# A change to a kernel

A Trainium2 kernel in Tile for eight cores. Each change is traced through the code before it is run; then its result is given, and at the end why.

## The inputs

From the reference program:

~~~python
kernel_name = 'mk_audio_tower_d1_tok_audfeat2048_r4_aa2db9'
~~~

The reference program's inputs, by name, type and shape, before any split over the cores:

~~~text
x: bfloat16 [64, 750, 1]
L0_tok_W: bfloat16 [512, 128]
L0_tok_b: bfloat16 [512]
L0_attn_Wq: bfloat16 [512, 512]
L0_attn_Wk: bfloat16 [512, 512]
L0_attn_Wv: bfloat16 [512, 512]
L0_attn_Wo: bfloat16 [512, 512]
L0_ffn_w_gate_up: bfloat16 [4096, 512]
L0_ffn_w_down: bfloat16 [512, 2048]
~~~

## The kernel

This version passes the check below.

~~~python
import math
import ml_dtypes
import numpy as np
import concourse.bass as bass
from concourse import mybir
from concourse.libnrt import get_dma_mask_from_physical, logical_to_physical_core_id
BF = mybir.dt.bfloat16
F32 = mybir.dt.float32
ACTF = mybir.ActivationFunctionType
ALU = mybir.AluOpType
AX = mybir.AxisListType
ET = mybir.EngineType
NB, NT, D, H, DH = 8, 10, 512, 16, 32
TOK = NB * NT
SR = 104
def input_shard_spec():
    return {
        "x": (("core_a", "core_b", "hbm"), None, None),
        "L0_ffn_w_down": (None, ("core_b", "hbm")),
    }
class Cols:
    def __init__(self):
        self.n, self.parts = 0, []
    def add(self, a):
        full = np.zeros((128, a.shape[1]), np.float32)
        full[: a.shape[0]] = a
        self.parts.append(full)
        s = slice(self.n, self.n + a.shape[1])
        self.n += a.shape[1]
        return s
    def data(self):
        return np.concatenate(self.parts, 1)
def _tables():
    inv = 1.0 / 10000.0 ** (np.arange(0, DH, 2, dtype=np.float64) / DH)
    ang = np.arange(NT, dtype=np.float64)[:, None] * inv[None, :]
    cos = np.concatenate([np.cos(ang), np.cos(ang)], 1).T
    sin = np.concatenate([np.sin(ang), -np.sin(ang)], 1).T
    sc = 1.0 / math.sqrt(DH)
    row_h = np.full(128, -1)
    row_q = np.zeros(128, int)
    for hh in range(2):
        for h in range(4):
            for q in range(NT):
                row_h[hh * 64 + h * NT + q] = hh * 4 + h
                row_q[hh * 64 + h * NT + q] = q
    k = np.arange(NT)
    f, b, s = Cols(), Cols(), Cols()
    C = {}
    C["ropeq"] = f.add(np.tile(np.concatenate([cos, sin], 1) * sc, (4, 1)))
    C["ropek"] = f.add(np.tile(np.concatenate([cos, sin], 1), (4, 1)))
    C["same"] = b.add(((row_h[:SR, None] == row_h[None, :SR]) & (row_h[:SR, None] >= 0)).astype(float))
    C["tieb"] = s.add(np.tile(-4e-6 * k, NB)[None, :])
    sel = np.zeros((NT, SR))
    for p in range(SR):
        if row_h[p] >= 0:
            sel[row_q[p], p] = 1.0
    C["sel"] = s.add(sel)
    caus = np.where(k[None, :] <= np.arange(NT)[:, None], 0.0, -1e30)
    C["caus"] = s.add(np.tile(caus, (1, NB)))
    near = np.abs(np.arange(NT)[:, None] - k[None, :]) <= 1
    C["apart"] = s.add(
        np.concatenate([np.tile(np.where(near == w, caus, -1e30), (1, NB)) for w in (True, False)], 1)
    )
    bm = np.zeros((TOK, TOK))
    for p in range(TOK):
        bm[p, p // NT * NT : p // NT * NT + NT] = 1.0
    C["bmask"] = b.add(bm)
    return C, f.data(), b.data()[:SR], s.data()[:NT]
def kernel(tc, ins, outs):
    with (
        tc.sbuf_pool(name="sb", bufs=1) as sb,
        tc.psum_pool(name="ps", bufs=1) as ps,
        tc.manual_schedule(engines={ET.PE, ET.Activation, ET.DVE, ET.Pool, ET.SP}),
    ):
        _body(tc, ins, outs, sb, ps)
def _body(tc, ins, outs, sb, ps):
    nc = tc.nc
    G = [list(range(8))]
    QN = 4
    NI = 2048 // QN // 128
    NP = QN - 1
    SH = TOK // 2
    C, fnp, bnp, snp = _tables()
    ftab_d = nc.inline_tensor(fnp, name="ftab")
    stab_d = nc.inline_tensor(snp.astype(ml_dtypes.bfloat16), name="stab")
    btab_d = nc.inline_tensor(bnp.astype(ml_dtypes.bfloat16), name="btab")
    pat = sb.tile([TOK, 128], BF, name="pat")
    xa = ins["x"][:, :, :]
    zeros = sb.tile([128, 512], BF, name="zeros")
    nc.vector.memset(zeros[:], 0.0)
    bcol = sb.tile([128, 4], BF, name="bcol")
    nc.scalar.dma_start(out=bcol[:], in_=ins["L0_tok_b"][:].rearrange("(c p) -> p c", p=128))
    nc.gpsimd.dma_start(out=pat[:], in_=bass.AP(xa.tensor, 0, [[750, NB], [64, NT], [1, 128]]))
    identt = sb.tile([128, 128], BF, name="identt")
    nc.gpsimd.memset(identt[:], 0.0)
    nc.gpsimd.affine_select(
        out=identt[:], in_=identt[:], compare_op=ALU.not_equal, fill=1.0, base=0, pattern=[[-1, 128]], channel_multiplier=1
    )
    ident = identt[:]
    ftab = sb.tile([128, fnp.shape[1]], F32, name="ftab_s")
    nc.gpsimd.dma_start(out=ftab[:], in_=ftab_d[:, :])
    def load_T(name, src):
        rows, cols = src.shape
        t = sb.tile([128, cols // 128, rows], BF, name=name)
        nc.sync.dma_start_transpose(out=t[:], in_=src)
        return t
    def load(name, src):
        t = sb.tile([128, src.shape[0] // 128, src.shape[1]], BF, name=name)
        nc.scalar.dma_start(out=t[:], in_=src.rearrange("(r p) i -> p r i", p=128))
        return t
    wtok = load_T("wtok", ins["L0_tok_W"][:, :])
    wq1n = load("wq1n", ins["L0_attn_Wq"][256:512, :])
    wq = [load_T("wq0", ins["L0_attn_Wq"][0:256, :]), sb.tile([128, 4, 256], BF, name="wq1")]
    wk = [load_T(f"wk{a}", ins["L0_attn_Wk"][a * 256 : a * 256 + 256, :]) for a in range(2)]
    won = sb.tile([128, 4, D], BF, name="won")
    for r in range(2):
        nc.sync.dma_start(
            out=won[:, 2 * r : 2 * r + 2],
            in_=ins["L0_attn_Wo"][256 * r : 256 * r + 256, :].rearrange("(r p) i -> p r i", p=128),
        )
    wv = load_T("wv", ins["L0_attn_Wv"][:, :])
    wgu = ins["L0_ffn_w_gate_up"]
    wg = sb.tile([128, 4, NI * 128], BF, name="wg")
    wu = sb.tile([128, 4, NI * 128], BF, name="wu")
    wdn = sb.tile([128, 4, NI * 128], BF, name="wdn")
    wdr = ins["L0_ffn_w_down"][:, :].rearrange("(r p) i -> p r i", p=128)
    def load_wd(hf):
        nc.sync.dma_start(out=wdn[:, 2 * hf : 2 * hf + 2], in_=wdr[:, 2 * hf : 2 * hf + 2])
    for arm in tc.SwitchCoreId([ET.SP], n=256):
        g0 = arm.logical % QN * (NI * 128)
        load_wd(0)
        load_wd(1)
        nc.sync.dma_start_transpose(out=wg[:], in_=wgu[g0 : g0 + NI * 128, :])
        nc.sync.dma_start_transpose(out=wu[:], in_=wgu[2048 + g0 : 2048 + g0 + NI * 128, :])
    ones = sb.tile([128, 128], BF, name="ones")
    nc.vector.memset(ones[:], 1.0)
    eps = sb.tile([128, 1], F32, name="eps")
    nc.vector.memset(eps[:], 1e-5)
    c80 = sb.tile([128, 1], F32, name="c80")
    nc.vector.memset(c80[:], 80.0)
    neg1 = sb.tile([128, NB], F32, name="neg1")
    nc.vector.memset(neg1[:], -1.0)
    tiny = sb.tile([1, 2], F32, name="tiny")
    nc.vector.memset(tiny[:], 0.0)
    nc.scalar.preload_act_table_set("natural_log_exp_and_others")
    negd = sb.tile([128, 1], BF, name="negd")
    nc.vector.memset(negd[:], -1.0 / D)
    qb = [sb.tile([128, 2, NB, 4, NT], BF, name=f"qb{a}") for a in range(2)]
    every = sb.tile([SH, 2, 2, 8, 256], BF, name="every")
    for a in range(2):
        nc.gpsimd.memset(qb[a][:], 0.0)
    stab = sb.tile([NT, snp.shape[1]], BF, name="stab_s")
    nc.gpsimd.dma_start(out=stab[:], in_=stab_d[:, :])
    btab = sb.tile([SR, bnp.shape[1]], BF, name="btab_s")
    bmask = btab[0:TOK, C["bmask"]]
    tieb = stab[0:1, C["tieb"]]
    xp = sb.tile([128, NP, 4, TOK], BF, name="xp")
    rsp = sb.tile([128, NP, TOK], F32, name="rsp")
    yp = sb.tile([NP * SH, 2, 2, 256], BF, name="yp")
    sel3 = sb.tile([NP * SH, SH], BF, name="sel3")
    nc.gpsimd.tensor_tensor(sel3[:], ident[0 : NP * SH, 0:SH], ident[0 : NP * SH, SH : 2 * SH], ALU.add)
    nc.gpsimd.tensor_tensor(sel3[:], sel3[:], ident[0 : NP * SH, 2 * SH : 3 * SH], ALU.add)
    nc.gpsimd.dma_start(out=btab[:], in_=btab_d[:, :])
    def acc4(name):
        return ps.tile([128, 2, 2, TOK], F32, name=name, tag="mm", bufs=4)
    r0 = ps.tile([TOK, D], F32, name="r0", tag="r", bufs=1)
    def warm(n, cols=320):
        for _ in range(n):
            nc.tensor.matmul(r0[:, 0:cols], lhsT=zeros[:, 0:TOK], rhs=zeros[:, 0:cols], start=True, stop=True)
    wqt = [ps.tile([128, 2, 256], BF, name=f"wqt{i}", tag="mm", bufs=4) for i in range(2)]
    qa, ka = [acc4("q0"), acc4("q1")], [acc4("k0"), acc4("k1")]
    warm(9)
    pt_ps = ps.tile([128, TOK], BF, name="pt_ps", tag="sm", bufs=2)
    nc.tensor.transpose(pt_ps[:], pat[:], ident[0:TOK, 0:TOK])
    warm(1)
    ws = [sb.tile([128, 1], F32, name=f"ws{i}") for i in range(2)]
    wjunk = sb.tile([128, 256], BF, name="wjunk")
    nc.scalar.activation(wjunk[:], wtok[:, 0, 0:256], ACTF.Copy, accum_out=ws[0][:])
    nc.vector.tensor_reduce(out=ws[1][:], in_=wtok[:, 0, 256:512], axis=AX.X, op=ALU.add)
    pT = sb.tile([128, TOK], BF, name="pT")
    nc.scalar.copy(pT[:], pt_ps[:])
    wneg = sb.tile([128, 128], BF, name="wneg")
    nc.vector.scalar_tensor_tensor(
        wneg[:], ws[0][:].broadcast_to([128, 128]), ws[1][:], negd[:].broadcast_to([128, 128]), ALU.add, ALU.mult
    )
    bs_ps = ps.tile([128, 4], F32, name="bs_ps", tag="sm", bufs=2)
    nc.tensor.matmul(bs_ps[:], lhsT=ones[:], rhs=bcol[:], start=True, stop=True)
    bs = sb.tile([128, 1], F32, name="bs")
    nc.vector.tensor_reduce(out=bs[:], in_=bs_ps[:], axis=AX.X, op=ALU.add)
    bcc = sb.tile([128, 4], F32, name="bcc")
    nc.vector.scalar_tensor_tensor(bcc[:], bs[:].broadcast_to([128, 4]), -1.0 / D, bcol[:], ALU.mult, ALU.add)
    def token_T(accs, stop):
        for m in range(4):
            nc.tensor.matmul(
                accs[m // 2][:, m % 2, :],
                lhsT=wtok[:, 0, m * 128 : (m + 1) * 128],
                rhs=pT[:],
                start=(m % 2 == 0),
                stop=False,
                skip_group_check=True,
            )
        for acc in accs:
            nc.tensor.matmul(
                acc[:],
                lhsT=wneg[:],
                rhs=pT[:].unsqueeze(1).broadcast_to([128, 2, TOK]),
                start=False,
                stop=stop,
                skip_group_check=True,
            )
    def rstd(sq, name):
        ss = ps.tile([128, TOK], F32, name=name + "_ss", tag="sm", bufs=2)
        for c in range(4):
            nc.tensor.matmul(ss[:], lhsT=ones[:], rhs=sq[:, c, :], start=(c == 0), stop=(c == 3))
        lv = sb.tile([128, TOK], F32, name=name + "_lv")
        nc.scalar.activation(lv[:], ss[:], ACTF.Ln, scale=1.0 / D, bias=eps[:])
        rs = sb.tile([128, TOK], F32, name=name + "_rs")
        nc.scalar.activation(rs[:], lv[:], ACTF.Exp, scale=-0.5)
        return rs, lv
    hT = [ps.tile([128, 2, TOK], F32, name=f"hT{i}", tag=("h", "sm")[i], bufs=(1, 2)[i]) for i in range(2)]
    token_T(hT, True)
    sq1 = sb.tile([128, 4, TOK], BF, name="sq1")
    xT = sb.tile([128, 4, TOK], BF, name="xT")
    vcopy, scopy = nc.vector.tensor_copy, nc.scalar.copy
    for i in range(2):
        s_ = slice(2 * i, 2 * i + 2)
        nc.vector.tensor_tensor(
            xT[:, s_], hT[i][:], bcc[:, s_].unsqueeze(2).broadcast_to([128, 2, TOK]), ALU.add
        )
    nc.scalar.activation(sq1[:, 0:2], xT[:, 0:2], ACTF.Square)
    nc.vector.tensor_tensor(sq1[:, 2:4], xT[:, 2:4], xT[:, 2:4], ALU.mult)
    for i in range(2):
        for c in range(2):
            for r in range(2):
                n = 2 * i + c
                nc.tensor.transpose(
                    wqt[i][:, c, r * 128 : (r + 1) * 128], wq1n[:, r, n * 128 : (n + 1) * 128], ident
                )
    scopy(wq[1][:, 0:2], wqt[0][:])
    rs1, _ = rstd(sq1, "l1")
    perm = sb.tile([128, 128], BF, name="perm")
    for h in range(2):
        nc.gpsimd.tensor_copy(
            perm[:].rearrange("p (h t d) -> p h t d", t=2, d=16)[:, :, h, :],
            ident.rearrange("p (h t d) -> p h t d", t=2, d=16)[:, :, 1 - h, :],
        )
    def proj(acc, w):
        for m in range(2):
            for c in range(4):
                nc.tensor.matmul(
                    acc[:, 0, m, :], lhsT=w[:, c, m * 128 : m * 128 + 128], rhs=xT[:, c, :], start=(c == 0), stop=(c == 3)
                )
    def rope_tab(eng, tab):
        t = sb.tile([128, 2, NB, NT], F32, name=tab + "_t")
        eng.tensor_tensor(
            t[:],
            ftab[:, C[tab]].rearrange("p (i q) -> p i q", i=2).unsqueeze(2).broadcast_to([128, 2, NB, NT]),
            rs1[:].rearrange("p (b q) -> p b q", b=NB).unsqueeze(1).broadcast_to([128, 2, NB, NT]),
            ALU.mult,
        )
        return t[:].rearrange("p i b q -> p i (b q)").unsqueeze(2).broadcast_to([128, 2, 2, TOK])
    def rope_mul(src, tb, name, eng=nc.vector):
        t = sb.tile([128, 2, 2, TOK], BF, name=name)
        eng.tensor_tensor(t[:], src.unsqueeze(1).broadcast_to([128, 2, 2, TOK]), tb, ALU.mult)
        return t
    def rope_add(acc, t, ps_=slice(0, 128)):
        for i, l_ in enumerate((ident, perm[:])):
            nc.tensor.matmul(acc, lhsT=l_[:, ps_], rhs=t[:, i], start=(i == 0), stop=(i == 1))
    def spread(a, src, copy, gs_):
        for g in gs_:
            gs = slice(32 * g, 32 * g + 32)
            copy(
                qb[a][gs].rearrange("p m b h q -> p (m b) h q")[:, :, g, :],
                src[gs].rearrange("p m (b q) -> p (m b) q", q=NT),
            )
    kT = [sb.tile([128, 2, NB, NT], BF, name=f"kT{a}") for a in range(2)]
    def keys(a, copy):
        copy(kT[a][:].rearrange("p m b q -> p m (b q)"), ka[a][:, 1])
    proj(qa[0], wq[0])
    vcopy(wq[1][:, 2:4], wqt[1][:])
    ropeq = rope_tab(nc.vector, "ropeq")
    ropek = rope_tab(nc.vector, "ropek")
    t0 = rope_mul(qa[0][:, 0], ropeq, "qt0")
    proj(qa[1], wq[1])
    q1s = sb.tile([128, 2, TOK], F32, name="q1s")
    scopy(q1s[:], qa[1][:, 0])
    t1 = rope_mul(q1s[:], ropeq, "qt1", nc.gpsimd)
    proj(ka[0], wk[0])
    proj(ka[1], wk[1])
    rope_add(qa[0][:, 1], t0)
    spread(0, qa[0][:, 1], scopy, range(4))
    t = rope_mul(ka[0][:, 0], ropek, "kt0")
    q1b = ps.tile([128, 2, TOK], F32, name="q1b", tag="h", bufs=1)
    rope_add(ka[0][:, 1], t)
    rope_add(qa[1][0:96, 1], t1, slice(0, 96))
    rope_add(q1b[96:128], t1, slice(96, 128))
    t = rope_mul(ka[1][:, 0], ropek, "kt1")
    keys(0, vcopy)
    spread(1, qa[1][:, 1], scopy, (0, 1, 2))
    spread(1, q1b[:], vcopy, (3,))
    rc1 = sb.tile([TOK, 1], F32, name="rc1")
    nc.scalar.dma_start(out=rc1[:], in_=rs1[0:1, :])
    sel = stab[0:NT, C["sel"]]
    caus = stab[0:NT, C["caus"]]
    bd = sb.tile([128, 4, 128], BF, name="bd")
    bneg = sb.tile([1, 1], F32, name="bneg")
    nc.gpsimd.tensor_scalar(bneg[:], bs[0:1, :], -1.0 / D, None, ALU.mult)
    same = sb.tile([SR, SR], F32, name="same")
    nc.gpsimd.tensor_copy(same[:], btab[0:SR, C["same"]])
    nc.gpsimd.tensor_tensor(
        bd[:],
        ident.unsqueeze(1).broadcast_to([128, 4, 128]),
        bcc[:].unsqueeze(2).broadcast_to([128, 4, 128]),
        ALU.mult,
    )
    scs = [ps.tile([SR, NB, NT], F32, name=f"sc{a}", tag="sm", bufs=2) for a in range(2)]
    for a in range(2):
        nc.tensor.matmul(
            scs[a][:].rearrange("p b k -> p (b k)"), lhsT=sel, rhs=caus, start=True, stop=False, skip_group_check=True
        )
    apart = [ps.tile([SR, 2, NB, NT], F32, name=f"xn{a}", tag="mm", bufs=4) for a in range(2)]
    for a in range(2):
        nc.tensor.matmul(
            apart[a][:].rearrange("p t b k -> p (t b k)"),
            lhsT=sel,
            rhs=stab[0:NT, C["apart"]],
            start=True,
            stop=False,
            skip_group_check=True,
        )
    nident = sb.tile([128, 128], BF, name="nident")
    nc.gpsimd.tensor_scalar(nident[:], ident, -1.0, None, ALU.mult)
    rope_add(ka[1][:, 1], t)
    keys(1, vcopy)
    def scores(a):
        for m in range(2):
            for b in range(NB):
                nc.tensor.matmul(
                    scs[a][m * 64 : m * 64 + 40, b, :],
                    lhsT=qb[a][:, m, b].rearrange("p h q -> p (h q)"),
                    rhs=kT[a][:, m, b, :],
                    start=False,
                    stop=(m == 1 and b == NB - 1),
                    skip_group_check=True,
                )
    def scores_apart(a):
        for m in range(2):
            for b in range(NB):
                nc.tensor.matmul(
                    apart[a][m * 64 : m * 64 + 40, :, b, :],
                    lhsT=qb[a][:, m, b].rearrange("p h q -> p (h q)"),
                    rhs=kT[a][:, m, b, :].unsqueeze(1).broadcast_to([128, 2, NT]),
                    start=False,
                    stop=(m == 1 and b == NB - 1),
                    skip_group_check=True,
                )
    scores(0)
    scores_apart(0)
    woc = sb.tile([128, 4, D], BF, name="woc")
    wt = []
    wmp = ps.tile([128, 4], F32, name="wmp", tag="h", bufs=1)
    def wo_turn(c, rs_=range(4)):
        if rs_[0] == 0:
            wt.append(ps.tile([128, D], BF, name=f"wt{c}", tag="mm", bufs=4))
        for r in rs_:
            nc.tensor.transpose(wt[c][:, r * 128 : (r + 1) * 128], won[:, r, c * 128 : (c + 1) * 128], ident)
    scores(1)
    scores_apart(1)
    wo_turn(0)
    wo_turn(1)
    for c in range(4):
        for r in range(4):
            nc.tensor.matmul(
                wmp[:, c : c + 1], lhsT=won[:, r, c * 128 : (c + 1) * 128], rhs=negd[:], start=(r == 0), stop=(r == 3)
            )
    def bc8(t):
        return t[:].unsqueeze(2).broadcast_to([SR, NB, NT])
    def two(shape, name, dt=F32):
        return [sb.tile(shape, dt, name=f"{name}{a}") for a in range(2)]
    SM, FU = [SR, NB], [SR, NB, NT]
    def top_of(src, name):
        t = sb.tile(SM, F32, name=name)
        nc.vector.tensor_reduce(out=t[:], in_=src, axis=AX.X, op=ALU.max)
        return t
    def total_of(src, name):
        t = sb.tile(SM, F32, name=name)
        nc.vector.tensor_reduce(out=t[:], in_=src, axis=AX.X, op=ALU.add)
        return t
    def inverse_of(src, name):
        t = sb.tile(SM, F32, name=name)
        nc.vector.reciprocal(t[:], src[:])
        return t
    e1, m1, m2, x2d = two(FU, "e1"), [None, None], [None, None], [None, None]
    eb, ez = two(FU, "eb"), two(FU, "ez")
    def less_top(a):
        s = sb.tile(FU, F32, name=f"as{a}")
        nc.vector.tensor_tensor(s[:], scs[a][:], bc8(m1[a]), ALU.subtract)
        nc.scalar.activation(e1[a][:], s[:], ACTF.Exp)
    def apart_less_top(a):
        x2d[a] = sb.tile([SR, 2, NB, NT], F32, name=f"xs{a}")
        nc.vector.tensor_tensor(
            x2d[a][:],
            apart[a][:],
            m2[a][:].unsqueeze(1).unsqueeze(3).broadcast_to([SR, 2, NB, NT]),
            ALU.subtract,
        )
        nc.scalar.activation(eb[a][:], x2d[a][:, 0], ACTF.Exp)
        c = sb.tile(FU, F32, name=f"cl{a}")
        nc.scalar.activation(c[:], x2d[a][:, 1], ACTF.Relu, scale=-1.0, bias=c80[0:SR, :])
        nc.scalar.activation(ez[a][:], c[:], ACTF.Exp, scale=-1.0, bias=c80[0:SR, :])
    m1[0] = top_of(scs[0][:], "m10")
    less_top(0)
    m1[1] = top_of(scs[1][:], "m11")
    m2[0] = top_of(apart[0][:, 0], "m20")
    less_top(1)
    apart_less_top(0)
    d1, r1 = [None, None], [None, None]
    d1[0] = total_of(e1[0][:], "d10")
    m2[1] = top_of(apart[1][:, 0], "m21")
    d1[1] = total_of(e1[1][:], "d11")
    r1[0] = inverse_of(d1[0], "r10")
    nc.gpsimd.remote_dma_hostgen_rebase()
    v = sb.tile([TOK, D], BF, name="v")
    v_ps = ps.tile([TOK, D], F32, name="v_ps", tag="r", bufs=1)
    def values(cs):
        for c in cs:
            nc.tensor.matmul(v_ps[:], lhsT=xT[:, c, :], rhs=wv[:, c, :], start=(c == 0), stop=(c == 3))
    def col_sum(a, p):
        tsf = tss[a][:].rearrange("p b k -> p (b k)")
        nc.tensor.matmul(tsf, lhsT=same[:], rhs=p[:].rearrange("p b k -> p (b k)"), start=False, stop=True)
        values(((), (1, 2, 3))[a])
    tss = [ps.tile(FU, F32, name=f"ts{a}", tag="sm", bufs=2) for a in range(2)]
    for a in range(2):
        nc.tensor.matmul(
            tss[a][:].rearrange("p b k -> p (b k)"), lhsT=ones[0:1, 0:SR], rhs=tieb, start=True, stop=False
        )
    values((0,))
    p1 = two(FU, "p1")
    def scale(a):
        nc.vector.tensor_tensor(p1[a][:], e1[a][:], bc8(r1[a]), ALU.mult)
        col_sum(a, p1[a])
    r1[1] = inverse_of(d1[1], "r11")
    scale(0)
    scale(1)
    apart_less_top(1)
    wh, ebn = two(FU, "wh"), two(FU, "ebn")
    bmr = sb.tile([TOK, TOK], BF, name="bmr")
    def join(a, eng):
        d2 = total_of(eb[a][:], f"d2{a}")
        w = sb.tile(FU, F32, name=f"w{a}")
        eng.tensor_tensor(w[:], ez[a][:], bc8(d2), ALU.add)
        nc.gpsimd.tensor_tensor(w[:], w[:], neg1[0:SR, :].unsqueeze(2).broadcast_to(FU), ALU.pow)
        nc.gpsimd.tensor_tensor(wh[a][:], ez[a][:], w[:], ALU.mult)
        r2 = inverse_of(d2, f"r2{a}")
        return lambda: nc.gpsimd.tensor_tensor(ebn[a][:], eb[a][:], bc8(r2), ALU.mult)
    norm0 = join(0, nc.vector)
    wo_turn(2)
    wo_turn(3)
    wmn = sb.tile([128, 4], F32, name="wmn")
    nc.scalar.copy(wmn[:], wmp[:])
    woneg = sb.tile([128, 4], BF, name="woneg")
    nc.scalar.copy(woneg[:], wmp[:])
    def wo_out(c):
        nc.scalar.activation(woc[:, c, :], wt[c][:], ACTF.Identity, bias=wmn[:, c : c + 1])
    for c in range(3):
        wo_out(c)
    nc.gpsimd.tensor_copy(rsp[0:1, 0, 0:1], p1[0][0:1, 0, 0:1])
    at = [ps.tile([128, 2, TOK], F32, name="at0", tag="mm", bufs=4)]
    h2 = [ps.tile([128, 2, TOK], F32, name=f"h2{i}", tag=("h", "mm")[i], bufs=(1, 4)[i]) for i in range(2)]
    token_T(h2, False)
    for m in range(4):
        nc.tensor.matmul(
            h2[m // 2][:, m % 2, :], lhsT=bd[:, m, :], rhs=ones[:, 0:TOK], start=False, stop=False, skip_group_check=True
        )
    wd = sb.tile([128, NI, D], BF, name="wd")
    wdt = [None, None]
    wdt[0] = ps.tile([128, 2, D], BF, name="wdt0", tag="mm", bufs=4)
    at.append(ps.tile([128, 1, TOK], F32, name="at1", tag="mm", bufs=4))
    wdt[1] = ps.tile([128, 2, D], BF, name="wdt1", tag="r", bufs=1)
    def wd_out(i, t):
        (nc.scalar.copy if i else nc.vector.tensor_copy)(wd[:, 2 * i + t], wdt[i][:, t])
    def wd_turn(i, rs_=range(4)):
        for r in rs_:
            for t in range(2):
                c = 2 * i + t
                nc.tensor.transpose(
                    wdt[i][:, t, r * 128 : (r + 1) * 128], wdn[:, r, c * 128 : (c + 1) * 128], ident
                )
    wd_turn(0, (0, 1))
    hot, hw, hwb = two(FU, "hot"), two(FU, "hw"), two(FU, "hwb", BF)
    def is_top(a):
        mx = top_of(tss[a][:], f"hm{a}")
        nc.vector.tensor_tensor(hot[a][:], tss[a][:], bc8(mx), ALU.is_ge)
    is_top(0)
    norm1 = join(1, nc.vector)
    norm0()
    norm1()
    is_top(1)
    nc.scalar.copy(v[:], v_ps[:])
    aT = sb.tile([128, 4, TOK], BF, name="aT")
    bm = bmr[:].unsqueeze(1).broadcast_to([TOK, 4, TOK]).rearrange("p h (b q) -> p h b q", b=NB)
    tp = [ps.tile([TOK, SR], F32, name=f"tp{a}", tag="sm", bufs=2) for a in range(2)]
    tps = [sb.tile([TOK, SR], BF, name=f"tps{a}") for a in range(2)]
    def turn(a, p):
        for i, (l_, r_) in enumerate(((hwb[a], ident), (p, nident[:]))):
            nc.tensor.matmul(
                tp[a][:], lhsT=l_[:].rearrange("p b k -> p (b k)"), rhs=r_[0:SR, 0:SR], start=(i == 0), stop=(i == 1)
            )
        if a == 0:
            wd_turn(0, (2, 3))
    bh = [None, None]
    for a in range(2):
        nc.vector.tensor_tensor(hw[a][:], hot[a][:], wh[a][:], ALU.mult)
        nc.scalar.copy(hwb[a][:], hw[a][:])
    for a in range(2):
        bh[a] = top_of(hw[a][:], f"bh{a}")
    nc.vector.tensor_scalar(bmr[:], bmask, rc1[:], None, ALU.mult)
    for a in range(2):
        p = sb.tile(FU, BF, name=f"p2{a}")
        nc.vector.scalar_tensor_tensor(p[:], bc8(bh[a]), -1.0, ebn[a][:], ALU.add, ALU.mult)
        turn(a, p)
    wd_turn(1, (0, 1, 3))
    nc.vector.tensor_copy(tps[0][:], tp[0][:])
    nc.scalar.copy(tps[1][:], tp[1][:])
    wo_out(3)
    at.append(ps.tile([128, 1, TOK], F32, name="at2", tag="sm", bufs=2))
    for m in range(4):
        a, mm, ai = m // 2, m % 2, max(m - 1, 0)
        pb = sb.tile([TOK, 4, NB, NT], BF, name=f"pb{m}")
        src = tps[a][:, mm * 64 : mm * 64 + 40].rearrange("p (h q) -> p h q", h=4)
        nc.vector.tensor_tensor(pb[:], src.unsqueeze(2).broadcast_to([TOK, 4, NB, NT]), bm, ALU.mult)
        for g in range(4):
            h = m * 4 + g
            nc.tensor.matmul(
                at[ai][32 * g : 32 * g + 32, mm if m < 2 else 0, :],
                lhsT=v[:, 32 * h : 32 * h + 32],
                rhs=pb[:, g].rearrange("p b q -> p (b q)"),
                start=True,
                stop=True,
            )
        if m == 1:
            wd_turn(1, (2,))
        if m:
            nc.scalar.copy((aT[:, 0:2], aT[:, 2:3], aT[:, 3:4])[ai], at[ai][:])
    for t in range(2):
        wd_out(0, t)
    for c in range(4):
        for m in range(4):
            nc.tensor.matmul(
                h2[m // 2][:, m % 2, :],
                lhsT=woc[:, c, m * 128 : (m + 1) * 128],
                rhs=aT[:, c, :],
                start=False,
                stop=(m % 2 == 1 and c == 3),
                skip_group_check=True,
            )
    mn = ps.tile([1, TOK], F32, name="mn", tag="sm", bufs=2)
    nc.tensor.matmul(mn[:], lhsT=wneg[:, 0:1], rhs=pT[:], start=True, stop=False)
    for c in range(4):
        nc.tensor.matmul(mn[:], lhsT=woneg[:, c : c + 1], rhs=aT[:, c, :], start=False, stop=(c == 3))
    x2 = sb.tile([128, 4, TOK], BF, name="x2")
    sq2 = sb.tile([128, 4, TOK], BF, name="sq2")
    nc.scalar.copy(x2[:, 0:2], h2[0][:])
    nc.vector.tensor_copy(x2[:, 2:4], h2[1][:])
    nc.scalar.activation(sq2[:, 0:2], h2[0][:], ACTF.Square)
    nc.vector.tensor_tensor(sq2[:, 2:4], x2[:, 2:4], x2[:, 2:4], ALU.mult)
    wd_out(1, 0)
    mrow = sb.tile([1, TOK], F32, name="mrow")
    nc.vector.tensor_scalar(mrow[:], mn[:], bneg[:], -1.0, ALU.add, ALU.mult)
    mean = sb.tile([SH, 2], F32, name="mean")
    for s in range(2):
        nc.sync.dma_start(out=mean[:, s : s + 1], in_=mrow[0:1, s * SH : s * SH + SH])
    def gate_up(w, acc, x, t0, n):
        for t in range(n):
            for c in range(4):
                nc.tensor.matmul(
                    acc[:, t],
                    lhsT=w[:, c, (t0 + t) * 128 : (t0 + t + 1) * 128],
                    rhs=x(c),
                    start=(c == 0),
                    stop=(c == 3),
                )
    def act_in(gp, rs, n, cols, name):
        gs = sb.tile([128, n, cols], F32, name=name + "_gs")
        nc.vector.tensor_tensor(gs[:], gp[:], rs.unsqueeze(1).broadcast_to([128, n, cols]), ALU.mult)
        sg = sb.tile([128, n, cols], F32, name=name + "_sg")
        nc.scalar.activation(sg[:], gs[:], ACTF.Silu)
        return sg
    def act_out(sg, up, n, cols, name):
        hh = sb.tile([128, n, cols], BF, name=name + "_hh")
        nc.vector.tensor_tensor(hh[:], sg[:], up[:], ALU.mult)
        return hh
    with tc.collective(replica_groups=G, shared_outs=[xp[:], rsp[:], yp[:], every[:]], sems=13) as cc:
        s_r, s_l, *s_p = cc.sems
        s_x, s_y, s_g = s_p[:NP], s_p[NP : NP + 4], s_p[NP + 4 :]
        def arms():
            for arm in tc.SwitchCoreId([ET.Pool], n=256):
                src = int(arm) % 128
                def to(lg, arm=arm, src=src):
                    dst = logical_to_physical_core_id(lg, arm.node_id_4)
                    return dst, get_dma_mask_from_physical(src, dst), get_dma_mask_from_physical(dst, src)
                yield arm, arm.logical, to
        sent = {}
        def send(arm, to, out, in_, sem):
            dst, mask, _ = to
            cc.remote_dma(
                out, in_, remote_sem=sem, pid=dst % 8, routing_id=arm.pa.rid, dma_engine_mask=mask, local_sem=s_l
            )
            sent[int(arm)] = sent.get(int(arm), 0) + ones_in(mask)
        def ones_in(m):
            return bin(m).count("1")
        QE = 16
        for arm, lg, to in arms():
            for j in range(NP):
                assert ones_in(to(lg ^ (j + 1))[2]) == QE
                send(arm, to(lg ^ (j + 1)), xp[:, j], x2[:], s_x[j])
        gp = ps.tile([128, NI, TOK], F32, name="gp", tag="mm", bufs=4)
        up = ps.tile([128, NI, TOK], F32, name="up", tag="h", bufs=1)
        gate_up(wg, gp, lambda c: x2[:, c, :], 0, 2)
        rs2, lv2 = rstd(sq2, "l2")
        std2 = sb.tile([128, TOK], F32, name="std2")
        nc.scalar.activation(std2[:], lv2[:], ACTF.Exp, scale=0.5)
        rc2 = sb.tile([SH, 2], F32, name="rc2")
        for s in range(2):
            nc.sync.dma_start(out=rc2[:, s : s + 1], in_=rs2[0:1, s * SH : s * SH + SH])
        nc.scalar.preload_act_table_set("silu_and_others")
        gate_up(wg, gp[:, 2:4], lambda c: x2[:, c, :], 2, 2)
        gate_up(wu, up, lambda c: x2[:, c, :], 0, NI)
        for arm, lg, to in arms():
            for j in range(NP):
                send(arm, to(lg ^ (j + 1)), rsp[:, j], rs2[:], s_r)
        x2s = sb.tile([128, 4, TOK], F32, name="x2s")
        nc.gpsimd.tensor_tensor(x2s[:], x2[:], std2[:].unsqueeze(1).broadcast_to([128, 4, TOK]), ALU.mult)
        cc.wait_inc(s_r, NP * QE, acquire=[rsp[:]])
        sg = act_in(gp, rs2[:], NI, TOK, "own")
        wd_out(1, 1)
        PC = NP * TOK
        gq = [ps.tile([128, 2, PC], F32, name=f"gq{i}", tag="mm", bufs=4) for i in range(NI // 2)]
        for j in range(NP):
            cc.wait_inc(s_x[j], QE, acquire=[xp[:, j]])
            for i, js in (((0, (0,)), (1, (0,))), (), ((0, (1, 2)), (1, (1, 2))))[j]:
                for jj in js:
                    gate_up(wg, gq[i][:, :, jj * TOK : (jj + 1) * TOK], lambda c: xp[:, jj, c, :], 2 * i, 2)
        gs = [sb.tile([128, NI, NP, SH], F32, name=f"gs{s}") for s in range(2)]
        sgq = [sb.tile([128, NI, NP, SH], F32, name=f"sgq{s}") for s in range(2)]
        hq = [[sb.tile([128, 2, NP * SH], BF, name=f"hq{s}{i}") for i in range(2)] for s in range(2)]
        uq = [ps.tile([128, NI, NP * SH], F32, name=f"uq{s}", tag="mm", bufs=4) for s in range(2)]
        def gate_in(i, s):
            ts = slice(s * SH, s * SH + SH)
            nc.vector.tensor_tensor(
                gs[s][:, 2 * i : 2 * i + 2],
                gq[i][:].rearrange("p t (j s q) -> p t j s q", j=NP, s=2)[:, :, :, s],
                rsp[:, :, ts].unsqueeze(1).broadcast_to([128, 2, NP, SH]),
                ALU.mult,
            )
        for s in range(2):
            ts = slice(s * SH, s * SH + SH)
            for i in range(NI // 2):
                gate_in(i, s)
            nc.scalar.activation(sgq[s][:], gs[s][:], ACTF.Silu)
            gate_up(wu, uq[s], lambda c: xp[:, :, c, ts], 0, NI)
        for s in range(2):
            for i in range(NI // 2):
                ts = slice(2 * i, 2 * i + 2)
                nc.vector.tensor_tensor(
                    hq[s][i][:], sgq[s][:, ts].rearrange("p t j q -> p t (j q)"), uq[s][:, ts], ALU.mult
                )
            if s == 0:
                hh = act_out(sg, up, NI, TOK, "own")
        of = outs[0][:, :, :].rearrange("b n d -> (b n) d").rearrange("(r p) d -> p r d", r=8)
        pieces = [(s, f) for f in range(2) for s in range(2)]
        z = sb.tile([128, 4, TOK], BF, name="z")
        def own_start(f):
            return ps.tile([128, 2, TOK], F32, name=f"po{f}", tag="mm", bufs=4)
        def own(f, po, c):
            cs = slice((2 * f + c) * 128, (2 * f + c + 1) * 128)
            for t in range(NI):
                nc.tensor.matmul(
                    po[:, c, :], lhsT=wd[:, t, cs], rhs=hh[:, t, :], start=(t == 0), stop=(t == NI - 1)
                )
        def residual(f, po):
            fs = slice(2 * f, 2 * f + 2)
            nc.vector.tensor_tensor(z[:, fs], po[:], x2s[:, fs], ALU.add)
        ys = sb.tile([NP * SH, 2, 2, 256], BF, name="ys")
        pp = [ps.tile([NP * SH, 256], F32, name=f"pp{i}", tag="mm", bufs=4) for i in range(4)]
        def down(i, t):
            s, f = pieces[i]
            nc.tensor.matmul(
                pp[i][:],
                lhsT=hq[s][t // 2][:, t % 2],
                rhs=wd[:, t, f * 256 : f * 256 + 256],
                start=(t == 0),
                stop=(t == NI - 1),
            )
        def ready(i, copy):
            s, f = pieces[i]
            copy(ys[:, s, f], pp[i][:])
        po0 = own_start(0)
        for i, copy in enumerate((scopy, scopy, scopy, scopy)):
            for t in range(NI):
                down(i, t)
            ready(i, copy)
            if i == 0:
                for c in range(2):
                    own(0, po0, c)
                residual(0, po0)
        for arm, lg, to in arms():
            for i, (s, f) in enumerate(pieces):
                for j in range(NP):
                    js = slice(j * SH, j * SH + SH)
                    send(arm, to(lg ^ (j + 1)), yp[js, s, f], ys[js, s, f], s_y[i])
        po1 = own_start(1)
        sm = [
            [
                ps.tile([SH, 128], F32, name=f"sm{i}{k}", tag=tag, bufs={"r": 1, "h": 1, "sm": 2, "mm": 4}[tag])
                for k, tag in enumerate((("r", "h"), ("sm", "mm"), ("sm", "mm"))[i])
            ]
            for i in range(3)
        ]
        def own_rows(i):
            s, f = pieces[i]
            for c in range(2):
                nc.tensor.matmul(
                    sm[i][c][:], lhsT=z[:, 2 * f + c, s * SH : s * SH + SH], rhs=ident,
                    start=True, stop=False, skip_group_check=True,
                )
        def finish(i):
            s, f = pieces[i]
            cc.wait_inc(s_y[i], NP * QE, acquire=[yp[:, s, f]])
            rc, mean_ = rc2[:, s : s + 1], mean[:, s : s + 1]
            for k, t in enumerate(sm[i]):
                nc.tensor.matmul(
                    t[:], lhsT=sel3[:], rhs=yp[:, s, f, k * 128 : k * 128 + 128], start=False, stop=True, skip_group_check=True
                )
            for k, t in enumerate(sm[i]):
                o_ = every[:, s, f, 0, k * 128 : k * 128 + 128]
                if k:
                    nc.scalar.activation(o_, t[:], ACTF.Identity, scale=rc, bias=mean_)
                else:
                    nc.vector.tensor_scalar(o_, t[:], rc, mean_, ALU.mult, ALU.add)
        own_rows(0)
        finish(0)
        for c in range(2):
            own(1, po1, c)
        residual(1, po1)
        sm.append([ps.tile([SH, 128], F32, name=f"sm3{k}", tag="rh"[k], bufs=1) for k in range(2)])
        for i in range(1, 4):
            own_rows(i)
            finish(i)
        for arm, lg, to in arms():
            r = lg % 8
            for i, (s, f) in enumerate(pieces):
                if r:
                    send(arm, to(lg - r), every[:, s, f, r, :], every[:, s, f, 0, :], s_g[i])
                else:
                    cc.wait_inc(
                        s_g[i], sum(ones_in(to(lg + q)[2]) for q in range(1, 8)), acquire=[every[:, s, f]]
                    )
            cc.wait_inc(s_l, sent[int(arm)], block_collective=True)
        for arm in tc.SwitchCoreId([ET.SP], n=256):
            if arm.logical % 8 == 0:
                for s, f in pieces:
                    nc.sync.dma_start(
                        out=of[s * SH : s * SH + SH, :, f * 256 : f * 256 + 256], in_=every[:, s, f]
                    )
~~~

## The check

Each version is built for the chip and then run in the instruction-level simulator with its race detector on. The run must end, and the outputs must be finite and agree with the reference within bounds. A version can fail by a data race, a semaphore race, a deadlock, NaN or inf, wrong values, a read of memory that it has not written, or a refusal by the build. The simulator fills memory that was never written with NaN and refuses most reads of bytes that still belong to an earlier tile. Tile gives a tile its slot at its first write; tiles of one tag take their slots in the order in which the code first writes them, while other ready work may be reordered; a deadlock over slots is found when the kernel is built.

## Change 1, to the kernel above

~~~diff
--- before.py
+++ after.py
@@ -136,10 +136,6 @@
     nc.vector.memset(ones[:], 1.0)
     eps = sb.tile([128, 1], F32, name="eps")
     nc.vector.memset(eps[:], 1e-5)
-    c80 = sb.tile([128, 1], F32, name="c80")
-    nc.vector.memset(c80[:], 80.0)
-    neg1 = sb.tile([128, NB], F32, name="neg1")
-    nc.vector.memset(neg1[:], -1.0)
     tiny = sb.tile([1, 2], F32, name="tiny")
     nc.vector.memset(tiny[:], 0.0)
     nc.scalar.preload_act_table_set("natural_log_exp_and_others")
@@ -318,8 +314,10 @@
         nc.tensor.matmul(
             scs[a][:].rearrange("p b k -> p (b k)"), lhsT=sel, rhs=caus, start=True, stop=False, skip_group_check=True
         )
-    apart = [ps.tile([SR, 2, NB, NT], F32, name=f"xn{a}", tag="mm", bufs=4) for a in range(2)]
-    for a in range(2):
+    apart = [
+        ps.tile([SR, 2, NB, NT], F32, name=f"xn{a}", tag=("r", "mm")[a], bufs=(1, 4)[a]) for a in range(2)
+    ]
+    def apart_mask(a):
         nc.tensor.matmul(
             apart[a][:].rearrange("p t b k -> p (t b k)"),
             lhsT=sel,
@@ -328,8 +326,9 @@
             stop=False,
             skip_group_check=True,
         )
-    nident = sb.tile([128, 128], BF, name="nident")
-    nc.gpsimd.tensor_scalar(nident[:], ident, -1.0, None, ALU.mult)
+    apart_mask(0)
+    nident = sb.tile([SR, SR], BF, name="nident")
+    nc.gpsimd.tensor_scalar(nident[:], ident[0:SR, 0:SR], -1.0, None, ALU.mult)
     rope_add(ka[1][:, 1], t)
     keys(1, vcopy)
     def scores(a):
@@ -355,6 +354,7 @@
                     skip_group_check=True,
                 )
     scores(0)
+    apart_mask(1)
     scores_apart(0)
     woc = sb.tile([128, 4, D], BF, name="woc")
     wt = []
@@ -406,17 +406,18 @@
         )
         nc.scalar.activation(eb[a][:], x2d[a][:, 0], ACTF.Exp)
         c = sb.tile(FU, F32, name=f"cl{a}")
-        nc.scalar.activation(c[:], x2d[a][:, 1], ACTF.Relu, scale=-1.0, bias=c80[0:SR, :])
-        nc.scalar.activation(ez[a][:], c[:], ACTF.Exp, scale=-1.0, bias=c80[0:SR, :])
+        nc.gpsimd.tensor_scalar(c[:], x2d[a][:, 1], -40.0, None, ALU.max)
+        nc.scalar.activation(ez[a][:], c[:], ACTF.Exp, scale=-1.0)
     m1[0] = top_of(scs[0][:], "m10")
     less_top(0)
     m1[1] = top_of(scs[1][:], "m11")
     m2[0] = top_of(apart[0][:, 0], "m20")
     less_top(1)
     apart_less_top(0)
+    m2[1] = top_of(apart[1][:, 0], "m21")
     d1, r1 = [None, None], [None, None]
     d1[0] = total_of(e1[0][:], "d10")
-    m2[1] = top_of(apart[1][:, 0], "m21")
+    apart_less_top(1)
     d1[1] = total_of(e1[1][:], "d11")
     r1[0] = inverse_of(d1[0], "r10")
     nc.gpsimd.remote_dma_hostgen_rebase()
@@ -442,28 +443,21 @@
     r1[1] = inverse_of(d1[1], "r11")
     scale(0)
     scale(1)
-    apart_less_top(1)
     wh, ebn = two(FU, "wh"), two(FU, "ebn")
     bmr = sb.tile([TOK, TOK], BF, name="bmr")
-    def join(a, eng):
-        d2 = total_of(eb[a][:], f"d2{a}")
+    d2 = [None, None]
+    def join(a):
+        d2[a] = total_of(eb[a][:], f"d2{a}")
         w = sb.tile(FU, F32, name=f"w{a}")
-        eng.tensor_tensor(w[:], ez[a][:], bc8(d2), ALU.add)
-        nc.gpsimd.tensor_tensor(w[:], w[:], neg1[0:SR, :].unsqueeze(2).broadcast_to(FU), ALU.pow)
-        nc.gpsimd.tensor_tensor(wh[a][:], ez[a][:], w[:], ALU.mult)
-        r2 = inverse_of(d2, f"r2{a}")
-        return lambda: nc.gpsimd.tensor_tensor(ebn[a][:], eb[a][:], bc8(r2), ALU.mult)
-    norm0 = join(0, nc.vector)
-    wo_turn(2)
-    wo_turn(3)
-    wmn = sb.tile([128, 4], F32, name="wmn")
-    nc.scalar.copy(wmn[:], wmp[:])
-    woneg = sb.tile([128, 4], BF, name="woneg")
-    nc.scalar.copy(woneg[:], wmp[:])
-    def wo_out(c):
-        nc.scalar.activation(woc[:, c, :], wt[c][:], ACTF.Identity, bias=wmn[:, c : c + 1])
-    for c in range(3):
-        wo_out(c)
+        nc.gpsimd.tensor_tensor(w[:], ez[a][:], bc8(d2[a]), ALU.mult)
+        lw = sb.tile(FU, F32, name=f"lw{a}")
+        nc.scalar.activation(lw[:], w[:], ACTF.Ln, bias=1.0)
+        nc.scalar.activation(wh[a][:], lw[:], ACTF.Exp, scale=-1.0)
+    def norm(a):
+        r2 = inverse_of(d2[a], f"r2{a}")
+        nc.gpsimd.tensor_tensor(ebn[a][:], eb[a][:], bc8(r2), ALU.mult)
+    join(0)
+    join(1)
     nc.gpsimd.tensor_copy(rsp[0:1, 0, 0:1], p1[0][0:1, 0, 0:1])
     at = [ps.tile([128, 2, TOK], F32, name="at0", tag="mm", bufs=4)]
     h2 = [ps.tile([128, 2, TOK], F32, name=f"h2{i}", tag=("h", "mm")[i], bufs=(1, 4)[i]) for i in range(2)]
@@ -492,10 +486,9 @@
         mx = top_of(tss[a][:], f"hm{a}")
         nc.vector.tensor_tensor(hot[a][:], tss[a][:], bc8(mx), ALU.is_ge)
     is_top(0)
-    norm1 = join(1, nc.vector)
-    norm0()
-    norm1()
+    norm(0)
     is_top(1)
+    norm(1)
     nc.scalar.copy(v[:], v_ps[:])
     aT = sb.tile([128, 4, TOK], BF, name="aT")
     bm = bmr[:].unsqueeze(1).broadcast_to([TOK, 4, TOK]).rearrange("p h (b q) -> p h b q", b=NB)
@@ -512,9 +505,20 @@
     for a in range(2):
         nc.vector.tensor_tensor(hw[a][:], hot[a][:], wh[a][:], ALU.mult)
         nc.scalar.copy(hwb[a][:], hw[a][:])
+    wmn = sb.tile([128, 4], F32, name="wmn")
+    nc.scalar.copy(wmn[:], wmp[:])
+    woneg = sb.tile([128, 4], BF, name="woneg")
+    nc.scalar.copy(woneg[:], wmp[:])
+    def wo_out(c):
+        nc.scalar.activation(woc[:, c, :], wt[c][:], ACTF.Identity, bias=wmn[:, c : c + 1])
+    for c in range(2):
+        wo_out(c)
     for a in range(2):
         bh[a] = top_of(hw[a][:], f"bh{a}")
     nc.vector.tensor_scalar(bmr[:], bmask, rc1[:], None, ALU.mult)
+    wo_turn(2)
+    wo_turn(3)
+    wo_out(2)
     for a in range(2):
         p = sb.tile(FU, BF, name=f"p2{a}")
         nc.vector.scalar_tensor_tensor(p[:], bc8(bh[a]), -1.0, ebn[a][:], ALU.add, ALU.mult)
~~~

### Trace

1. Hunks in order.
 - `c80` and `neg1` (tiles and memsets) go.
 - `apart[0]` moves from tag `mm` to tag `r` (1 slot); `apart[1]` stays in `mm`; the mask matmul becomes `apart_mask(a)`.
 - `apart_mask(0)` is called in the old place; `nident` shrinks to [104,104].
 - `apart_mask(1)` follows `scores(0)`.
 - In `apart_less_top`, the Relu/Exp pair becomes a Pool `max` with -40 and `Exp` with scale -1.
 - `m2[1]` and `apart_less_top(1)` move earlier.
 - `join` becomes mult, Ln, Exp; `norm(a)` is split off; `wo_turn(2)`, `wo_turn(3)`, `wmn`, `woneg` and `wo_out(0..2)` leave this place.
 - `norm(0)` and `norm(1)` sit around `is_top(1)`.
 - `wmn`, `woneg`, `wo_out(0..1)`, `wo_turn(2..3)` and `wo_out(2)` reappear after the `hwb` copies.

2. Removed names. `c80` was read only in the two replaced activations, and `neg1` only in the removed `pow`. The old closure `norm0` and its calls go together. Nothing dangles.

3. Do the new formulas give the same `wh`? Old: c = relu(80 - x), ez = exp(80 - c) = exp(min(x,80)), wh = ez/(ez + d2). New: c = max(x,-40), ez = exp(-c), w = ez·d2, lw = ln(w + 1), wh = exp(-lw) = 1/(1 + d2·exp(-x)), which is ez_old/(ez_old + d2). The meaning of `ez` is inverted, and its only reader is `join`, which is changed to match.

4. Extremes. A masked far key has x near -1e30, so c = -40 and ez is about 2.35e17. Near causal keys are at most two (k = q-1 and q), so d2 is between 1 and about 2 plus exact zeros. Then w is at most about 4.7e17, finite, and wh is about 2e-18 where the old code had 0, which is negligible after the bf16 copy. For x = 100, exp(-100) is nearly 0, lw = 0, wh = 1, as before. Pad rows 40..63 have zero `sel` columns, so the mask matmul writes 0 there: x = 0, eb = 1, d2 = 10, w = 10. All finite. The selection `hot` comes from `tss`, fed by `p1`, which is unchanged; an error of some hundred ULP in `wh` cannot flip a choice.

5. Operand legality. `nc.gpsimd.tensor_scalar(c[:], x2d[a][:, 1], -40.0, None, ALU.max)` reads `x2d`, an SBUF tile, so the PSUM ban on GpSimd is not touched. `w` multiplies two SBUF tiles. `bias=1.0` is a scalar where `eps` was a tile; the Trainium skill (ScalarE: Activation LUTs) allows an immediate or a per-partition pointer. How the builder lowers that constant is not printed; 1.0 is a small remaining risk. Ln and Exp share the preloaded `natural_log_exp_and_others`, and the `silu_and_others` preload comes later.

6. `nident` is used as `r_[0:SR, 0:SR]` with `r_ = nident[:]`: exactly [104,104], written whole before `turn`. Closed.

7. Tag `r`: first writes are r0 (warm), apart0, v_ps, wdt1. r0 is last touched by `warm(1)`. v_ps is first written by `values((0,))`, which waits for the last reader of apart0, the DVE subtraction in `apart_less_top(0)`. That DVE work needs `scores_apart(0)` and `scores(1)`, both earlier on PE. wdt1 waits for `nc.scalar.copy(v[:], v_ps[:])`, traced before `wd_turn(1, (0, 1, 3))`. No cycle.

8. PSUM bits. `apart_mask(0)` and `apart_mask(1)` each carry `start=True`, cover 104 partitions and so clear all four quadrants of their own bank. `apart_mask(1)` precedes `scores_apart(1)`. No other open group shares either bank.

9. Tag `mm`, 4 slots, in PE order: wqt0, wqt1, q0, q1, k0, k1, apart1, wt0, wt1, h21, wdt0, wt2, wt3, at0, at1. apart1 waits for q0 (`spread(0, ...)`), wt0 for q1, wt1 for k0 (`keys(0)`), h21 for k1 (`keys(1)`): all done before. wdt0 waits for apart1, freed by `apart_less_top(1)` on DVE. wt2 waits for wt0, freed by `wo_out(0)`; wt3 waits for wt1, freed by `wo_out(1)`; both are on ACT ahead of anything that needs wt2. at0 waits for `wo_out(2)`, at1 for `wo_out(3)`. `wo_out(3)` sits behind the `tps[1]` copy, which needs `turn(1, p)`, on PE before `at`. Closed, provided ACT reaches `wo_out(0)`.

10. Tag `h`: q1b, wmp, h2[0], up. Here the new order matters: `token_T(h2, False)` is now written in the code before `nc.scalar.copy(wmn[:], wmp[:])` and `woneg`. Does PE, stalled on the wmp slot, block the reads that free it? ACT queue before `wmn`: e1, eb0, ez0, eb1, ez1, lw0, wh0, lw1, wh1, `v`, hwb0, hwb1. `v` needs `values((1, 2, 3))`, issued in `col_sum(1)`, before `token_T`. hwb needs `hw`, which needs `is_top(a)`, which needs `col_sum(a)`, also before. lw needs Pool `w`, from `ez` and `d2`. The `norm` work on DVE and Pool needs only `d2` and `eb`. Nothing in the chain needs PE work from `token_T` on. The release depends on all accessors of wmp, so the stall is finite and no read comes after the bank is given away.

11. Other queues. Pool: c0 waits x2d[0]; c1 waits x2d[1]; then the rebase, w0, w1, the copy into `rsp`, ebn0, ebn1. x2d[1] needs m21 and `scores_apart(1)`, not anything from Pool. ACT ez0 waits for c0, while Pool's c0 waits only for DVE. DVE: m20, less_top(1), x2d0, m21, d10, x2d1, d11, with `d10` waiting on e1[0], which ACT runs early. No cycle.

12. Tag `sm`: scs0, scs1, tss0, tss1, tp0, tp1, at2, mn. tp0 waits for `is_top(0)` and tp1 for `is_top(1)`, both ahead of `turn`. Unaffected by the moves.

13. First writers of moved data. `woc[:, 0..1]` come from wt0 and wt1 with `wmn` just written; `woc[:, 2]` follows `wo_turn(2)`; all four are written before the `h2` matmuls. `woneg` is written before `mn`. The collective section, its semaphores and sends are untouched. SBUF growth is `lw0` and `lw1` (320 bytes per partition each), less the removed tiles: small.

14. Weighing. The algebra holds at both clamps, the slot chains are acyclic, and Tile orders the new cross-engine accesses. The riskiest point is h2[0] taking wmp's bank while its readers stand later in the code; it closes at `nc.scalar.copy(woneg[:], wmp[:])`, whose inputs all precede `token_T` on PE. The residual risks are that slot order and the 1.0 bias at build. The forecast is a pass.

Verdict before the run: it passes the check (chance of passing: 83 in 100).

### Result

The version passed the check.

## Why change 1 passed

A near version read memory that it had not written, or went out of bounds:

~~~text
concourse.bass_interp.WorkerFailure: Worker process crashed during simulation: 1 (exit code 1), 2 (exit code 1), 3 (exit code 1), 4 (exit code 1), 5 (exit code 1), 6 (exit code 1), 7 (exit code 1), 8 (exit code 1)
Worker 1 raised RuntimeError: Attempt to read data for sbuf tensor woc_1376 (id: 63) accessed memory that's uninitialized
(The other workers' errors are in this exception's `raised`, and on stderr.)
~~~

From that version to this one (the hunks that bear on the fault; 10 others are left out):

~~~diff
--- before.py
+++ after.py
@@ -519,4 +519,5 @@
     wo_turn(2)
     wo_turn(3)
+    wo_out(2)
     for a in range(2):
         p = sb.tile(FU, BF, name=f"p2{a}")
~~~

The change could most easily have broken in the third quarter of `woc`. The old `for c in range(3)` became `for c in range(2)`, so `woc[:, 2, :]` is no longer written by the loop. Its only remaining writer is the added `wo_out(2)` after `wo_turn(3)`; `wo_out(3)` fills the last quarter later.

All four quarters are read: the loop `for c in range(4)` feeds `lhsT=woc[:, c, m * 128 : (m + 1) * 128]` to the `h2` matmuls.

The near version lacks that call. All eight workers crashed; the one error printed, worker 1's, says that a read of `woc_1376` "accessed memory that's uninitialized". The one differing line printed, `wo_out(2)`, writes `woc[:, 2, :]`, so that quarter is the part left unwritten; the message itself names no index. In the kernel before the change, `range(3)` protected it.

The order is also right: `wo_turn(2)` precedes `wo_out(2)`, and `wmn` is written before it. The rule, that every byte of `woc` which the `h2` matmuls read must first have been written, comes from the check and the message. Tile orders accesses but supplies no missing write.

The trace in hindsight. The forecast was right. Step 13 decided it: "`woc[:, 2]` follows `wo_turn(2)`; all four are written before the `h2` matmuls", which is the write the near version lacks. Step 14 instead ranked the `h2[0]` and `wmp` slot as riskiest; that order also holds. Recounted: 104 partitions span four quadrants, `lw0` and `lw1` take 320 bytes each, and `w` peaks near 4.7e17. Step 5 left the lowering of `bias=1.0` open, and the pass settles that the build and simulator accept it. The pass likewise settles that the slot orders of steps 9 and 10 do not deadlock. Neither was run on a chip.

To carry over. When a loop that fills slices of a tile is shortened and the rest is moved, list the writer of every slice the consumer loop reads, and check that each comes after its own source.
